# A change to a kernel

A Trainium2 kernel in raw Bass. Each change is traced through the code before it is run; then its result is given, and at the end why.

## The inputs

From the reference program:

~~~python
kernel_name = 'mk_xattn_ffn_d2_seqx_r8_5f6793'
~~~

The reference program's inputs, by name, type and shape:

~~~text
x: float32 [2, 256, 512]
ctx_4096: float32 [2, 512, 512]
mask_BxSxS2_ff0: float32 [2, 256, 512]
L0_xattn_x1_scale: float32 [1]
L0_xattn_x1_zp: float32 [1]
L0_xattn_x2_scale: float32 [1]
L0_xattn_x2_zp: float32 [1]
L0_ffn_w_gate: float32 [1376, 512]
L0_ffn_w_up: float32 [1376, 512]
L0_ffn_w_down: float32 [512, 1376]
L1_xattn_wq: float32 [512, 4096]
L1_xattn_wk: float32 [512, 1024]
L1_xattn_wv: float32 [512, 1024]
L1_xattn_wo: float32 [4096, 512]
L1_ffn_gate_w: float32 [1376, 512]
L1_ffn_up_w: float32 [1376, 512]
L1_ffn_down_w: float32 [512, 1376]
L1_ffn_gate_scale: float32 []
L1_ffn_up_scale: float32 []
L1_ffn_down_scale: float32 []
~~~

## The kernel

This version passes the check below. Parts that the changes do not touch are left out, as marked.

~~~python
from contextlib import ExitStack
import numpy as np
import concourse.bass as bass
from concourse import mybir
ALU = mybir.AluOpType
ACT = mybir.ActivationFunctionType
AX = mybir.AxisListType
F32 = mybir.dt.float32
F32R = mybir.dt.float32r
BF16 = mybir.dt.bfloat16
FP8 = mybir.dt.float8e4
U32 = mybir.dt.uint32
U16 = mybir.dt.uint16
I32 = mybir.dt.int32
P = 128
BATCH, SEQ, D, CTX = 2, 256, 512, 512
TOK = BATCH * SEQ
NT = TOK // P
KD = D // P
CTOK = BATCH * CTX
NCT = CTOK // P
NH, NKV, DH = 32, 8, 128
GROUP = NH // NKV
INTER = 1376
NI = -(-INTER // P)
IPAD = NI * P
BLK = 32
NMX = 3 * NI
MXT = 4
NFULL = NMX // MXT
NCH = NFULL + 1
CH = MXT * D
ROW_BANKS = ([4, 5, 0, 1], [4, 5, 6, 7])
POOL_ADDS = (1, 2, 3, 4)
L0_AT = 4
EXP_MASK = 0x7F800000
ROUND = 1.5 * 2.0 ** 23
NUNIT = NH * BATCH // 2
QT = SEQ // P
NTILE = 4
BIG = 3.0e38
class Tally:
    def __init__(self, sem):
        self.sem, self.n = sem, 0
    def mark(self, instruction):
        instruction.then_inc(self.sem, 1)
        self.n += 1
def after(eng, sem, value):
    if isinstance(value, int) and value <= 0:
        return
    eng.wait_ge(sem, value)
def pool_adds(i):
    return i in POOL_ADDS
def first_keys(g):
    return isinstance(g, int) and g == 0
def within(index, count):
    return not isinstance(index, int) or 0 <= index < count
def build(nc, x, ctx_rows, ctx_cols, ctx_tiles, mask, scalars, ident, rope_k, rope_q, mxw, mxw_last,
          wk, wv, wq, wo, gate_w, up_w, down_w, k_scr, v_scr, out):
    with ExitStack() as ctx:
        def sem(name):
            return ctx.enter_context(nc.semaphore(name))
        def sb(name, shape, dt, scope=ctx):
            return scope.enter_context(nc.sbuf_tensor(name, shape, dt))
        ps = ctx.enter_context(nc.psum_tensor("ps", [P, 8 * 512], F32))
        psb = ps[:].bitcast(BF16)
        def bank(n, cols=512):
            return ps[:, n * 512:n * 512 + cols]
        def query_bank(head):
            return bank(7 if isinstance(head, int) and head == 1 else 6)
        def bank16(n, cols):
            return psb[:, n * 1024:n * 1024 + cols]
        X = sb("X", [P, NT, D], F32)
        xhat = sb("xhat", [P, NT, D], F32)
        idf = sb("idf", [P, P], F32)
        idb = sb("idb", [P, P], BF16)
        ones = sb("ones", [P, P], BF16)
        sc = sb("sc", [P, 8], F32)
        sx = sb("sx", [P, 8], F32)
        stats = sb("stats", [P, NT, 6], F32)
        meanvar = sb("meanvar", [P, NT, 2], F32)
        var_eps = sb("var_eps", [P, NT], F32)
        rstd = sb("rstd", [P, NT], F32)
        newton = sb("newton", [P, NT], F32)
        with ExitStack() as a:
            ropeK = sb("ropeK", [P, 2, CTX], F32, a)
            ctxT = sb("ctxT", [P, KD, CTOK], F32, a)
            wv_sb = sb("wv_sb", [P, KD, NKV * DH], F32, a)
            wk_sb = sb("wk_sb", [P, 2, KD, DH], F32, a)
            ctt = sb("ctt", [P, 2, KD, P], F32, a)
            k_cos = sb("k_cos", [P, 2, CTX], F32, a)
            k_swp = sb("k_swp", [P, 2, CTX], F32, a)
            v_st = sb("v_st", [P, 2, 512], F32, a)
            mx_raw = sb("mx_raw", [P, 2, CH], F32, a)
            mx_m = sb("mx_m", [P, CH], BF16, a)
            mx_w = sb("mx_w", [P, 2, CH], BF16, a)
            mx_q = sb("mx_q", [P, 2, CH], BF16, a)
            mx_amax = sb("mx_amax", [P, CH // BLK], F32, a)
            mx_e = sb("mx_e", [P, 2, CH // BLK], F32, a)
            mx_r = sb("mx_r", [P, 2, CH // BLK], F32, a)
            WT = sb("WT", [P, NMX, D], BF16, a)
            q1 = sb("q1", [P, NT, D], BF16, a)
            q1T = sb("q1T", [P, KD, TOK], BF16, a)
            rs1 = sb("rs1", [P, 2, NT], F32, a)
            col = sb("col", [P, D], F32, a)
            f6_amax = sb("f6_amax", [P, 64], F32, a)
            f6_e = sb("f6_e", [P, 64], F32, a)
            f6_r = sb("f6_r", [P, 64], F32, a)
            with ExitStack() as b:
                ctx_f = sb("ctx_f", [P, NCT, D], F32, b)
                q2 = sb("q2", [P, NCT, D], BF16, b)
            with ExitStack() as b:
                silu0 = sb("silu0", [P, 2, 512], F32, b)
                int0 = sb("int0", [P, IPAD], F32, b)
                f6 = sb("f6", [P, NT * D], FP8, b)
                f6c = sb("f6c", [P, NT * D], BF16, b)
                int_q = sb("int_q", [P, 2, IPAD], BF16, b)
                int_T = sb("int_T", [P, 2, IPAD], BF16, b)
        with ExitStack() as a:
            mask_sb = sb("mask_sb", [P, NT, CTX], F32, a)
            ropeQ = sb("ropeQ", [P, 2, SEQ], F32, a)
            xt = sb("xt", [P, 2, KD, TOK], F32R, a)
            kr = sb("kr", [P, 2, CTX], F32, a)
            vr = sb("vr", [P, 2, 4, DH], F32, a)
            kt = sb("kt", [P, 2, 2, CTX], F32R, a)
            vt = sb("vt", [P, 2, 2, 4, DH], F32R, a)
            wq_raw = sb("wq_raw", [P, 2, KD, DH], F32, a)
            wq_sb = sb("wq_sb", [P, 2, 2, KD, DH], F32R, a)
            wo_raw = sb("wo_raw", [P, 2, D], F32, a)
            wo_sb = sb("wo_sb", [P, 2, 2, 2, D], F32R, a)
            oT = sb("oT", [P, 2, 2, 512], F32R, a)
            q_cos = sb("q_cos", [P, TOK], F32, a)
            q_swp = sb("q_swp", [P, TOK], F32, a)
# ... lines 134 to 149 left out
        ctxT_in = [sem(f"ctxT_in{i}") for i in range(2)]
        wv_in = [sem(f"wv_in{i}") for i in range(2)]
        rk_in = sem("rk_in")
        wk_in = [sem(f"wk_in{i}") for i in range(2)]
        ctt_in = [sem(f"ctt_in{i}") for i in range(2)]
        mx_in = [sem(f"mx_in{i}") for i in range(2)]
        consts_ready = sem("consts_ready")
        scal_step = sem("scal_step")
        ln_step = sem("ln_step")
        ln_ready = sem("ln_ready")
        quant_step = sem("quant_step")
        q1_ready, q2_ready = sem("q1_ready"), sem("q2_ready")
        q1_turned, q1T_ready = sem("q1_turned"), sem("q1T_ready")
        l0_sums = sem("l0_sums")
        l0_done = sem("l0_done")
        mxa_step, mxq_step, mx_magic, mx_added = sem("mxa_step"), sem("mxq_step"), sem("mx_magic"), sem("mx_added")
        mx_scale, mx_scaled, mx_rounded = sem("mx_scale"), sem("mx_scaled"), sem("mx_rounded")
        mx_free = sem("mx_free")
        mx_ready, mx_turned, mx_kept = sem("mx_ready"), sem("mx_turned"), sem("mx_kept")
        k_sums, k_cosed, k_swapped = sem("k_sums"), sem("k_cosed"), sem("k_swapped")
        k_sined, k_roped = sem("k_sined"), sem("k_roped")
        k_stored = [sem(f"k_stored{i}") for i in range(2)]
        v_sums, v_copied = sem("v_sums"), sem("v_copied")
        v_stored = [sem(f"v_stored{i}") for i in range(2)]
        f6_step, f6_clipped, f6_read = sem("f6_step"), sem("f6_clipped"), sem("f6_read")
        gu_sums, silu_ready, inter_ready = sem("gu_sums"), sem("silu_ready"), sem("inter_ready")
        intq_ready, intq_turned, intT_ready = sem("intq_ready"), sem("intq_turned"), sem("intT_ready")
        down_sums, ffn0_done = sem("down_sums"), sem("ffn0_done")
        xh_turned, xth_ready, xtl_ready = sem("xh_turned"), sem("xth_ready"), sem("xtl_ready")
        mask_in, rq_in = sem("mask_in"), sem("rq_in")
        dve_past_wait, pool_past_wait = sem("dve_past_wait"), sem("pool_past_wait")
        wq_in = [sem(f"wq_in{i}") for i in range(2)]
        wo_in = [sem(f"wo_in{i}") for i in range(2)]
        kr_in = [sem(f"kr_in{i}") for i in range(2)]
        vr_in = [sem(f"vr_in{i}") for i in range(2)]
        wqh_ready, wq_split = sem("wqh_ready"), sem("wq_split")
        woh_ready, wo_split = sem("woh_ready"), sem("wo_split")
        kh_ready, k_split = sem("kh_ready"), sem("k_split")
# ... lines 188 to 201 left out
        def _(sp):
            def mx_load(i, p):
                after(sp, mx_free, i - 1)
                if isinstance(i, int) and i == NFULL:
                    sp.dma_start(mx_raw[:, p, 0:D], mxw_last).then_inc(mx_in[p], 16)
                else:
                    sp.dma_start(mx_raw[:, p], mxw[bass.ds(i, 1)].rearrange("o p c -> (o p) c")).then_inc(mx_in[p], 16)
            def k_load(i, p):
                after(sp, k_sums, 2 * (i - 1))
                sp.dma_start(wk_sb[:, p], wk[bass.ds(i, 1)].rearrange("o p k c -> (o p) k c")).then_inc(wk_in[p], 16)
            def v_load(i, p):
                after(sp, v_sums, 2 * (i - 1))
                sp.dma_start(ctt[:, p], ctx_tiles[bass.ds(i, 1)].rearrange("o p k c -> (o p) k c")).then_inc(ctt_in[p], 16)
            def kv_store(i):
                for n in range(2):
                    sp.wait_ge(k_roped, 2 * i + n + 1)
                    sp.dma_start(k_scr[bass.ds(i, 1), n].rearrange("o p c -> (o p) c"), k_cos[:, n]).then_inc(k_stored[n], 16)
                for n in range(2):
                    sp.wait_ge(v_copied, 2 * i + n + 1)
                    sp.dma_start(v_scr[4 * n:4 * n + 4, :, bass.ds(i, 1)].rearrange("g p o c -> p g (o c)"),
                                 v_st[:, n].rearrange("p (g c) -> p g c", g=4)).then_inc(v_stored[n], 16)
# ... lines 223 to 233 left out
            for n in range(2):
                sp.dma_start(wv_sb[:, :, n * 512:(n + 1) * 512],
                             wv[:, n * 512:(n + 1) * 512].rearrange("(k p) c -> p k c", p=P)).then_inc(wv_in[n], 16)
            v_load(1, 1)
            sp.dma_start(ctx_f[:], ctx_rows.rearrange("(t p) d -> p t d", p=P)).then_inc(ctx_in, 16)
            def step(i, j):
                k_load(i + 2, j)
                v_load(i + 2, j)
                mx_load(i + 2, j)
                kv_store(i)
# ... lines 244 to 252 left out
            for n in range(2):
                sp.wait_ge(k_stored[n], 16 * NKV)
                sp.wait_ge(v_stored[n], 16 * NCT)
            def wq_load(h, par):
                if within(h, NH):
                    after(sp, wq_split, h - 1)
                    sp.dma_start(wq_raw[:, par], wq[bass.ds(h, 1)].rearrange("o p k c -> (o p) k c")).then_inc(wq_in[par], 16)
            def wo_load(h, par):
                if within(h, NH):
                    after(sp, wo_split, h - 1)
                    sp.dma_start(wo_raw[:, par], wo[bass.ds(h, 1)].rearrange("o p c -> (o p) c")).then_inc(wo_in[par], 16)
            def keys_load(g, b):
                if within(g, NKV):
                    after(sp, k_split, 2 * (g - 1) + b + 1)
                    sp.dma_start(kr[:, b], k_scr[bass.ds(g, 1), b].rearrange("o p c -> (o p) c")).then_inc(kr_in[b], 16)
            def values_load(g, b):
                if within(g, NKV):
                    after(sp, v_split, 2 * (g - 1) + b + 1)
                    sp.dma_start(vr[:, b], v_scr[bass.ds(g, 1), :, 4 * b:4 * b + 4].rearrange("o p t c -> (o p) t c")).then_inc(vr_in[b], 16)
            def unit(U, u, g):
                wq_load(U + 4, u % 2)
                wo_load(U, u % 2)
                if u == 1:
                    keys_load(g + 1, 0)
                if u == 2:
                    keys_load(g + 1, 1)
                    values_load(g + 1, 0)
                if u == 3:
                    values_load(g + 1, 1)
# ... lines 282 to 291 left out
            for U in range(4):
                unit(U, U, 0)
            with sp.Fori(1, NKV - 1) as g:
                for u in range(4):
                    unit(4 * g + u, u, g)
            for U in range(NUNIT - 4, NUNIT):
                unit(U, U % 4, NKV - 1)
            def ffn_load(c, p):
                if within(c, NI):
                    after(sp, fw_split, 2 * c - 2)
                    for m, w in enumerate((gate_w, up_w, down_w)):
                        sp.dma_start(ffn_raw[:, p, m], w[bass.ds(c, 1)].rearrange("o p c -> (o p) c")).then_inc(fw_in[p], 16)
            sp.wait_ge(ffn0_done, NT)
            for c in range(2):
                for m, w in enumerate((gate_w, up_w, down_w)):
                    sp.dma_start(ffn_raw[:, c, m], w[c]).then_inc(fw_in[c], 16)
            with sp.Fori(0, (NI - 3) // 2) as it:
                for j in range(2):
                    ffn_load(2 * it + 2 + j, j)
            ffn_load(NI - 1, (NI - 1) % 2)
            for t in range(NT):
                sp.wait_ge(res_ready, t + 1)
                sp.dma_start(out[t * P:(t + 1) * P, :], res[:, t]).then_inc(stored, 16)
            sp.wait_ge(stored, 16 * NT)
        @block.tensor
        def _(pe):
            mm = nc.tensor.matmul
            def turn_quantised(turn):
                for t in range(NT):
                    for k in range(KD):
                        last = nc.tensor.transpose(bank16(0, 2048).rearrange("p (k c) -> p k c", k=KD)[:, k, t * P:(t + 1) * P],
                                                   q1[:, t, k * P:(k + 1) * P], idb[:])
                last.then_inc(q1_turned, 1)
                pe.wait_ge(q1T_ready, turn + 1)
            def attention0():
                pe.wait_ge(q1_ready, 1)
                pe.wait_ge(mx_kept, L0_AT - 1)
                turn_quantised(0)
                for n, s in enumerate((k_cosed, v_copied)):
                    pe.wait_ge(s, 2 * L0_AT)
                for b in range(BATCH):
                    pe.wait_ge(q2_ready, b + 1)
                    for t in range(2 * b, 2 * b + 2):
                        for k in range(KD):
                            last = mm(bank(4 + t), q1T[:, k, t * P:(t + 1) * P], q2[:, 4 * b + k], start=(k == 0), stop=(k == KD - 1))
                    for k in range(KD):
                        last = mm(bank(2 + b), ones[:], q2[:, 4 * b + k], start=(k == 0), stop=(k == KD - 1))
                    last.then_inc(l0_sums, 1)
            def mx_turn(i, p):
                pe.wait_ge(mx_ready, i + 1)
                after(pe, mx_kept, i - 1)
                for t in range(1 if isinstance(i, int) and i == NFULL else MXT):
                    for k in range(KD):
                        last = nc.tensor.transpose(bank16(2 * p, CH)[:, t * D + k * P:t * D + (k + 1) * P],
                                                   mx_w[:, p, t * D + k * P:t * D + (k + 1) * P], idb[:])
                last.then_inc(mx_turned, 1)
            def keys(i, p, turn):
                pe.wait_ge(wk_in[p], 16 * (turn + 1))
                for b in range(2):
                    if isinstance(turn, int) and turn == 0:
                        pe.wait_ge(ctxT_in[b], 16)
                    after(pe, k_cosed, 2 * (i - 1) + b + 1)
                    for k in range(KD):
                        last = mm(bank(4 + b), wk_sb[:, p, k], ctxT[:, k, b * CTX:(b + 1) * CTX], start=(k == 0), stop=(k == KD - 1))
                    last.then_inc(k_sums, 1)
            def values(i, p, turn):
                pe.wait_ge(ctt_in[p], 16 * (turn + 1))
                for n in range(2):
                    if isinstance(turn, int) and turn == 0:
                        pe.wait_ge(wv_in[n], 16)
                    after(pe, v_copied, 2 * (i - 1) + n + 1)
                    for k in range(KD):
                        last = mm(bank(6 + n), ctt[:, p, k], wv_sb[:, k, n * 512:(n + 1) * 512], start=(k == 0), stop=(k == KD - 1))
                    last.then_inc(v_sums, 1)
            keys(0, 0, 0)
            keys(1, 1, 0)
            values(0, 0, 0)
            pe.wait_ge(consts_ready, 2)
            mx_turn(0, 0)
            values(1, 1, 0)
            for i in range(2, L0_AT):
                keys(i, i % 2, i // 2)
                values(i, i % 2, i // 2)
                mx_turn(i - 1, (i - 1) % 2)
            attention0()
            with pe.Fori(L0_AT // 2, NFULL // 2) as it:
                for j in range(2):
                    pe.wait_ge(l0_done, 2)
                    keys(2 * it + j, j, it)
                    pe.wait_ge(l0_done, NT)
                    values(2 * it + j, j, it)
                    mx_turn(2 * it + j - 1, 1 - j)
            pe.wait_ge(q1_ready, 2)
            pe.wait_ge(mx_kept, NFULL - 1)
            turn_quantised(1)
            pe.wait_ge(k_cosed, 2 * NKV)
            pe.wait_ge(v_copied, 2 * NCT)
            slices = [(0, 4), (4, 8), (8, 11)]
            def gate_up(t):
                for c, (lo, hi) in enumerate(slices):
                    n = 3 * t + c
                    after(pe, inter_ready, n - 1)
                    w = (hi - lo) * P
                    for m in range(2):
                        for k in range(KD):
                            last = mm(bank(4 + 2 * (n % 2) + m, w).rearrange("p (t c) -> p t c", c=P), q1T[:, k, t * P:(t + 1) * P],
                                      WT[:, m * NI + lo:m * NI + hi, k * P:(k + 1) * P], start=(k == 0), stop=(k == KD - 1))
                    last.then_inc(gu_sums, 1)
            def turn_inter(t):
                pe.wait_ge(intq_ready, t + 1)
                after(pe, intT_ready, t)
                for c in range(NI):
                    last = nc.tensor.transpose(bank16(0, IPAD)[:, c * P:(c + 1) * P], int_q[:, t % 2, c * P:(c + 1) * P], idb[:])
                last.then_inc(intq_turned, 1)
            def down(t):
                pe.wait_ge(intT_ready, t + 1)
                after(pe, ffn0_done, t - 1)
                for c in range(NI):
                    last = mm(bank(2 + t % 2), int_T[:, t % 2, c * P:(c + 1) * P], WT[:, 2 * NI + c], start=(c == 0), stop=(c == NI - 1))
                last.then_inc(down_sums, 1)
            gate_up(0)
# ... lines 413 to 416 left out
            turn_inter(0)
            for t in range(2, NT):
                gate_up(t)
                down(t - 2)
                turn_inter(t - 1)
            down(NT - 2)
            turn_inter(NT - 1)
            down(NT - 1)
            def turn_rows(turn, banks):
                for t in range(NT):
                    pe.wait_ge(ln_ready, 4 * turn + t + 1)
                    for k in range(KD):
                        last = nc.tensor.transpose(bank(banks[k])[:, t * P:(t + 1) * P], xhat[:, t, k * P:(k + 1) * P], idf[:])
                        if t == NT - 1:
                            last.then_inc(xh_turned, 1)
            def three(out_ap, left, right, first, final):
                mm(out_ap, left[0], right[0], start=first, stop=False)
                mm(out_ap, left[0], right[1], start=False, stop=False)
                return mm(out_ap, left[1], right[0], start=False, stop=final)
            turn_rows(2, ROW_BANKS[0])
            def score(U, u, j, g):
                if not within(U, NUNIT):
                    return
                b, n, pair, hh = u % 2, 4 * U + j, (u // 2) % 2, j // 2
                if u < 2 and j == 0:
                    pe.wait_ge(k_split, 2 * g + b + 1)
                if b == 0 and j % 2 == 0:
                    pe.wait_ge(q_split, U + hh + 1)
                after(pe, exps, n - 1)
                cols = slice(b * SEQ + (j % 2) * P, b * SEQ + (j % 2) * P + P)
                three(bank(j % 2), [qt[:, pair, hh, s, cols] for s in range(2)], [kt[:, s, b] for s in range(2)],
                      True, True).then_inc(scores, 1)
            def turn_probs(U, u, j):
                V, v, i = (U, u, j - 3) if j == 3 else (U - 1, (u - 1) % 4, j + 1)
                if not within(V, NUNIT):
                    return
                n = 4 * V + i
                pe.wait_ge(probs, n + 1)
                after(pe, p_split, n - 1)
                for k in range(4):
                    last = nc.tensor.transpose(bank(2 + i % 2)[:, k * P:(k + 1) * P], prob[:, i, k * P:(k + 1) * P], idf[:])
                last.then_inc(p_turned, 1)
            def weigh(U, u, j, g):
                V, v, k = (U - 1, (u - 1) % 4, 0) if j == 3 else (U - 2, (u - 2) % 4, j + 1)
                if not within(V, NUNIT):
                    return
                b = v % 2
                if k == 0:
                    pe.wait_ge(p_split, 4 * V + 4)
                    after(pe, o_split, V - 1)
                    if v < 2:
                        pe.wait_ge(v_split, 2 * (g if u > 0 else g - 1) + b + 1)
                last = three(bank(4 + v % 2), [vt[:, s, b, k] for s in range(2)], [pT[:, v % 2, s, k] for s in range(2)],
                             k == 0, k == 3)
# ... lines 471 to 503 left out
            def unit(U, u, g):
                for j in range(4):
                    if j % 2 == 1:
                        project(U, u, j)
                    score(U, u, j, g)
                    turn_probs(U, u, j)
                    weigh(U, u, j, g)
                    query(U, u, j)
                    if j % 2 == 0:
                        project(U, u, j)
# ... lines 514 to 522 left out
            def gate_up1(c, p):
                pe.wait_ge(fw_split, 2 * c + 1)
                after(pe, int1_ready, c - 1)
                for m, done in ((0, g1_sums), (1, u1_sums)):
                    for k in range(KD):
                        if isinstance(c, int) and c == 0 and m == 0:
                            pe.wait_ge(xtl_ready, KD + k + 1)
                        last = three(bank(2 * m + p), [fw[:, p, m, s, k * P:(k + 1) * P] for s in range(2)],
                                     [xt_again[:, s, k] for s in range(2)], k == 0, k == KD - 1)
                    last.then_inc(done, 1)
            def down1(c, p):
                pe.wait_ge(fw_split, 2 * c + 2)
                pe.wait_ge(int1_split, c + 1)
                for t in range(NT):
                    last = three(bank(4 + t), [int1s[:, p, s, t * P:(t + 1) * P] for s in range(2)],
                                 [fw[:, p, 2, s] for s in range(2)], isinstance(c, int) and c == 0, isinstance(c, int) and c == NI - 1)
                    last.then_inc(d1_sums, 1)
            gate_up1(0, 0)
            gate_up1(1, 1)
            down1(0, 0)
            with pe.Fori(1, (NI - 1) // 2) as it:
                gate_up1(2 * it, 0)
                down1(2 * it - 1, 1)
                gate_up1(2 * it + 1, 1)
                down1(2 * it, 0)
            gate_up1(NI - 1, 0)
            down1(NI - 2, 1)
            down1(NI - 1, 0)
        @block.scalar
        def _(act):
            copy = nc.scalar.copy
            def keep_quantised(turn):
                act.wait_ge(q1_turned, turn + 1)
                copy(q1T[:].rearrange("p k c -> p (k c)"), bank16(0, 2048)).then_inc(q1T_ready, 1)
            def swap(i):
                for b in range(2):
                    act.wait_ge(k_sums, 2 * i + b + 1)
                    after(act, k_roped, 2 * (i - 1) + b + 1)
                    copy(k_swp[0:64, b], ps[64:128, (4 + b) * 512:(5 + b) * 512])
                    copy(k_swp[64:128, b], ps[0:64, (4 + b) * 512:(5 + b) * 512]).then_inc(k_swapped, 1)
            def copy_values(i):
                for n in range(2):
                    act.wait_ge(v_sums, 2 * i + n + 1)
                    after(act, v_stored[n], 16 * i)
                    copy(v_st[:, n], bank(6 + n)).then_inc(v_copied, 1)
            def mx_keep(i, p):
                act.wait_ge(mx_turned, i + 1)
                n = 1 if isinstance(i, int) and i == NFULL else MXT
                copy(WT[:, bass.ds(MXT * i, n)].rearrange("p t c -> p (t c)"), bank16(2 * p, n * D)).then_inc(mx_kept, 1)
            swap(0)
            swap(1)
            copy_values(0)
            mx_keep(0, 0)
            copy_values(1)
            for i in range(2, L0_AT):
                swap(i)
                copy_values(i)
                mx_keep(i - 1, (i - 1) % 2)
            keep_quantised(0)
            with act.Fori(L0_AT // 2, NFULL // 2) as it:
                for j in range(2):
                    swap(2 * it + j)
                    copy_values(2 * it + j)
                    mx_keep(2 * it + j - 1, 1 - j)
            keep_quantised(1)
            widths = [512, 512, 384]
            def silu(t):
                for c, w in enumerate(widths):
                    n = 3 * t + c
                    act.wait_ge(gu_sums, n + 1)
                    after(act, inter_ready, n - 1)
                    nc.scalar.activation(silu0[:, n % 2, 0:w], bank(4 + 2 * (n % 2), w), ACT.Silu).then_inc(silu_ready, 1)
            def keep_inter(t):
                act.wait_ge(intq_turned, t + 1)
                after(act, down_sums, t - 1)
                copy(int_T[:, t % 2], bank16(0, IPAD)).then_inc(intT_ready, 1)
            silu(0)
            mx_keep(NFULL - 1, 1)
# ... lines 601 to 606 left out
            keep_inter(NT - 1)
            def rows_high(turn, dst):
                for k in range(KD):
                    act.wait_ge(xh_turned, 4 * turn + k + 1)
                    copy(dst[:, 0, k], bank(ROW_BANKS[turn][k])).then_inc(xth_ready, 1)
            act.wait_ge(kr_in[0], 16)
            copy(kt[:, 0, 0], kr[:, 0]).then_inc(kh_ready, 1)
            act.wait_ge(kr_in[1], 16)
            copy(kt[:, 0, 1], kr[:, 1]).then_inc(kh_ready, 1)
            nc.scalar.activation(rsum[:, 0:1], sc[:, 0:1], ACT.Exp, scale=0.0)
            rows_high(0, xt)
            def exponent(U, u, j):
                if not within(U, NUNIT):
                    return
                n = 4 * U + j
                act.wait_ge(rowmax, n + 1)
                after(act, p_turned, n - 3)
                after(act, probs, n - 3)
                nc.scalar.activation(prob[:, j], bank(j % 2), ACT.Exp, bias=nmax[:, j:j + 1], scale=-1.0,
                                     accum_out=rsum[:, j:j + 1]).then_inc(exps, 1)
            def probs_high(U, u, j):
                V, v, i = (U, u, j - 3) if j == 3 else (U - 1, (u - 1) % 4, j + 1)
                if not within(V, NUNIT):
                    return
                n = 4 * V + i
                act.wait_ge(p_turned, n + 1)
                if i == 0:
                    after(act, pv_sums, V - 1)
                copy(pT[:, v % 2, 0, :, i * P:(i + 1) * P], bank(2 + i % 2).rearrange("p (k c) -> p k c", k=4)).then_inc(ph_ready, 1)
            def unit(U, u, g):
                for j in range(4):
                    if j == 0 and within(U + 2, NH):
                        H = U + 2
                        act.wait_ge(q_sums, H + 1)
                        after(act, q_roped, H)
                        copy(q_swp[0:64], query_bank(H)[64:128])
                        copy(q_swp[64:128], query_bank(H)[0:64]).then_inc(q_swapped, 1)
                    if j == 3 and within(U - 2, NUNIT):
                        V = U - 2
                        act.wait_ge(pv_sums, V + 1)
                        after(act, proj_sums, 2 * V - 2)
                        copy(oT[:, u % 2, 0], bank(4 + u % 2)).then_inc(oh_ready, 1)
                    probs_high(U, u, j)
                    exponent(U, u, j)
                    if j == 2 and within(U + 2, NH):
                        H, par = U + 2, (u + 2) % 4
                        act.wait_ge(q_roped, H + 1)
                        after(act, scores, 4 * U - 4 if u % 2 == 0 else 4 * U)
                        copy(qt[:, par // 2, par % 2, 0], q_cos[:]).then_inc(qh_ready, 1)
                    if j == 1 and u == 3 and not first_keys(g + 1) and within(g + 1, NKV):
                        act.wait_ge(kr_in[0], 16 * (g + 2))
                        after(act, scores, 4 * U)
                        copy(kt[:, 0, 0], kr[:, 0]).then_inc(kh_ready, 1)
                    if j == 1 and u == 0 and not first_keys(g) and within(g, NKV):
                        act.wait_ge(kr_in[1], 16 * (g + 1))
                        after(act, scores, 4 * U)
                        copy(kt[:, 0, 1], kr[:, 1]).then_inc(kh_ready, 1)
                    if j == 3 and u < 2 and within(g, NKV):
                        act.wait_ge(vr_in[u], 16 * (g + 1))
                        after(act, pv_sums, U - 1)
                        copy(vt[:, 0, u], vr[:, u]).then_inc(vh_ready, 1)
            for U in range(-3, 4):
                unit(U, U % 4, U // 4)
# ... lines 670 to 674 left out
            def silu_slice(c, p):
                act.wait_ge(g1_sums, c + 1)
                after(act, int1_ready, c - 1)
                nc.scalar.activation(silu1[:, p], bank(p), ACT.Silu, scale=sc[:, 4:5]).then_inc(silu1_ready, 1)
            def inter_high(c, p):
                act.wait_ge(int1_ready, c + 1)
                after(act, u1_sums, c + 1)
                copy(int1s[:, p, 0], int1[:, p]).then_inc(int1h_ready, 1)
            rows_high(1, xt_again)
            silu_slice(0, 0)
# ... lines 685 to 691 left out
        def _(pool):
# ... lines 693 to 696 left out
            def width(i):
                return D if isinstance(i, int) and i == NFULL else CH
            def scale_in(i, p):
                pool.wait_ge(mx_scale, i + 1)
                n = width(i)
                tt(blocks(mx_raw[:, p, 0:n]), blocks(mx_raw[:, p, 0:n]), over(mx_r[:, p, 0:n // BLK], n // BLK), ALU.mult).then_inc(mx_scaled, 1)
            def add_magic(i, p):
                if not pool_adds(i):
                    return
                pool.wait_ge(mx_magic, i + 1)
                n = width(i)
                tt(mx_raw[:, p, 0:n], mx_raw[:, p, 0:n], mx_m[:, 0:n], ALU.add).then_inc(mx_added, 1)
            def scale_out(i, p):
                pool.wait_ge(mx_rounded, i + 1)
                after(pool, mx_turned, i - 1)
                n = width(i)
                tt(blocks(mx_w[:, p, 0:n]), blocks(mx_q[:, p, 0:n]), over(mx_e[:, p, 0:n // BLK], n // BLK), ALU.mult).then_inc(mx_ready, 1)
            def fp6_out(dst, n, turn, done):
                pool.wait_ge(f6_clipped, turn + 1)
                tt(blocks(dst), blocks(f6c[:, 0:n]), over(f6_e[:, 0:n // BLK], n // BLK), ALU.mult).then_inc(done, 1)
            def key_sine(i):
                for b in range(2):
                    pool.wait_ge(k_swapped, 2 * i + b + 1)
                    tt(k_swp[:, b], k_swp[:, b], ropeK[:, 1], ALU.mult).then_inc(k_sined, 1)
            def key_rotate(i):
                for b in range(2):
                    pool.wait_ge(k_cosed, 2 * i + b + 1)
                    pool.wait_ge(k_sined, 2 * i + b + 1)
                    tt(k_cos[:, b], k_cos[:, b], k_swp[:, b], ALU.add).then_inc(k_roped, 1)
# ... lines 726 to 745 left out
            def split(high, low, raw, h_done, l_done, count):
                pool.sem_inc(pool_past_wait, 1)
                nc.gpsimd.tensor_scalar(high, raw, 1.0, 1.0, ALU.mult, ALU.mult).then_inc(h_done, 1)
                pool.wait_ge(h_done, count)
                tt(low, raw, high.bitcast(F32), ALU.subtract).then_inc(l_done, 1)
            def unit(U, u, g):
                for j in range(4):
# ... lines 753 to 782 left out
            for U in range(NUNIT - 4, NUNIT + 3):
                unit(U, U % 4, U // 4)
            def split_gate_up(c, p, turn):
                pool.wait_ge(fw_in[p], 48 * (turn + 1))
                after(pool, u1_sums, c - 1)
                pool.sem_inc(pool_past_wait, 1)
                for m in range(2):
                    nc.gpsimd.tensor_scalar(fw[:, p, m, 0], ffn_raw[:, p, m], 1.0, 1.0, ALU.mult, ALU.mult).then_inc(fwh_ready, 1)
                pool.wait_ge(fwh_ready, 3 * c + 2)
                tt(fw[:, p, 0:2, 1], ffn_raw[:, p, 0:2], fw[:, p, 0:2, 0].bitcast(F32), ALU.subtract).then_inc(fw_split, 1)
            def split_down(c, p):
                after(pool, d1_sums, NT * (c - 1))
                pool.sem_inc(pool_past_wait, 1)
                nc.gpsimd.tensor_scalar(fw[:, p, 2, 0], ffn_raw[:, p, 2], 1.0, 1.0, ALU.mult, ALU.mult).then_inc(fwh_ready, 1)
                pool.wait_ge(fwh_ready, 3 * c + 3)
                tt(fw[:, p, 2, 1], ffn_raw[:, p, 2], fw[:, p, 2, 0].bitcast(F32), ALU.subtract).then_inc(fw_split, 1)
            pool.wait_ge(pv_sums, NUNIT)
            split_gate_up(0, 0, 0)
# ... lines 801 to 810 left out
        def _(dve):
# ... lines 812 to 815 left out
            def chain(tally, instruction):
                tally.mark(instruction)
                dve.wait_ge(tally.sem, tally.n)
            def row_stats(t):
                ln.mark(nc.vector.bn_stats(stats[:, t], X[:, t]))
            def normalise(lo, hi):
# ... lines 822 to 832 left out
                for t in range(lo, hi):
                    ts(xhat[:, t], X[:, t], meanvar[:, t, 0:1], rstd[:, t:t + 1], ALU.subtract, ALU.mult).then_inc(ln_ready, 1)
            def layernorm():
                for t in range(NT):
                    row_stats(t)
                normalise(0, NT)
            def rows(ap):
                return ap.rearrange("p t d -> p (t d)")
            def fake_quant(dst, src, inv, zero, done):
                chain(quant, ts(src, src, inv, zero, ALU.mult, ALU.add))
                chain(quant, ts(src, src, 0.0, 255.0, ALU.max, ALU.min))
                ts(dst, src, ROUND, ROUND + 128.0, ALU.add, ALU.subtract).then_inc(done, 1)
            def quantise_rows():
                dve.wait_ge(x_in, 16)
                layernorm()
                dve.wait_ge(sc_in, 16)
                scal.mark(nc.vector.reciprocal(sx[:, 0:1], sc[:, 0:1]))
                scal.mark(nc.vector.reciprocal(sx[:, 1:2], sc[:, 2:3]))
                scal.mark(ts(sx[:, 2:3], sc[:, 1:2], -1.0, 128.0, ALU.mult, ALU.add))
                chain(scal, ts(sx[:, 3:4], sc[:, 3:4], -1.0, 128.0, ALU.mult, ALU.add))
                scal.mark(tt(sx[:, 4:5], sc[:, 0:1], sc[:, 2:3], ALU.mult))
                chain(scal, ts(sx[:, 5:6], sx[:, 3:4], float(D), None, ALU.mult))
                dve.wait_ge(ln_ready, NT)
                fake_quant(rows(q1[:]), rows(xhat[:]), sx[:, 0:1], sc[:, 1:2], q1_ready)
            def quantise_context(b):
                dve.wait_ge(ctx_in, 16)
                fake_quant(rows(q2[:, 4 * b:4 * b + 4]), rows(ctx_f[:, 4 * b:4 * b + 4]), sx[:, 1:2], sc[:, 3:4], q2_ready)
            def sum_rows():
                dve.wait_ge(q1_ready, 1)
                chain(quant, nc.vector.tensor_reduce(rs1[:, 0], q1[:], AX.X, ALU.add))
                chain(quant, ts(rs1[:, 1], rs1[:, 0], sx[:, 3:4], None, ALU.mult))
            def attention0():
                for b in range(BATCH):
                    dve.wait_ge(l0_sums, b + 1)
                    chain(quant, ts(col[:], bank(2 + b), sx[:, 5:6], sx[:, 2:3], ALU.add, ALU.mult))
                    for t in range(2 * b, 2 * b + 2):
                        quant.mark(stt(xhat[:, t], bank(4 + t), rs1[:, 1, t:t + 1], col[:], ALU.add, ALU.add))
                    dve.wait_ge(quant_step, quant.n)
                    for t in range(2 * b, 2 * b + 2):
                        stt(X[:, t], xhat[:, t], sx[:, 4:5], X[:, t], ALU.mult, ALU.add).then_inc(l0_done, 1)
                dve.wait_ge(l0_done, NT)
            def width(i):
                return D if isinstance(i, int) and i == NFULL else CH
            def mx_exponents(i, p, turn):
                n = width(i)
                m = n // BLK
                dve.wait_ge(mx_in[p], 16 * (turn + 1))
                after(dve, mx_ready, i - 1)
                nc.vector.tensor_reduce(mx_amax[:, 0:m], blocks(mx_raw[:, p, 0:n]), AX.X, ALU.max, apply_absolute_value=True).then_inc(mxa_step, 1)
                dve.wait_ge(mxa_step, 3 * i + 1)
                ts(mx_amax[:, 0:m], mx_amax[:, 0:m], 2.0 ** -100, None, ALU.max).then_inc(mxa_step, 1)
                dve.wait_ge(mxa_step, 3 * i + 2)
                ts(mx_e[:, p, 0:m].bitcast(U32), mx_amax[:, 0:m].bitcast(U32), EXP_MASK, None, ALU.bitwise_and).then_inc(mxa_step, 1)
                dve.wait_ge(mxa_step, 3 * i + 3)
                ts(mx_r[:, p, 0:m].bitcast(I32), mx_e[:, p, 0:m].bitcast(I32), -1.0, float(0x7F000000), ALU.mult, ALU.add).then_inc(mx_scale, 1)
            def mx_round(i, p, between):
                n = width(i)
                v = mx_raw[:, p, 0:n]
                dve.wait_ge(mx_scaled, i + 1)
                high = v.bitcast(U16).rearrange("p (n h) -> p n h", h=2)[:, :, 1]
                ts(mx_m[:, 0:n].bitcast(U16), high, EXP_MASK >> 16, None, ALU.bitwise_and).then_inc(mxq_step, 1)
                dve.wait_ge(mxq_step, i + 1)
                ts(mx_m[:, 0:n], mx_m[:, 0:n], 0.25, ROUND / 2.0, ALU.max, ALU.mult).then_inc(mx_magic, 1)
                between()
                if not pool_adds(i):
                    dve.wait_ge(mx_magic, i + 1)
                    tt(v, v, mx_m[:, 0:n], ALU.add).then_inc(mx_added, 1)
                dve.wait_ge(mx_added, i + 1)
                tt(mx_q[:, p, 0:n], v, mx_m[:, 0:n], ALU.subtract).then_inc(mx_free, 1)
                dve.wait_ge(mx_free, i + 1)
                ts(mx_q[:, p, 0:n], mx_q[:, p, 0:n], 1.5, -1.5, ALU.min, ALU.max).then_inc(mx_rounded, 1)
            def key_cosine(i):
                for b in range(2):
                    dve.wait_ge(k_swapped, 2 * i + b + 1)
                    after(dve, k_stored[b], 16 * i)
                    tt(k_cos[:, b], bank(4 + b), ropeK[:, 0], ALU.mult).then_inc(k_cosed, 1)
            def fp6(src, n):
                m = n // BLK
                chain(f6s, nc.vector.tensor_reduce(f6_amax[:, 0:m], blocks(src), AX.X, ALU.max, apply_absolute_value=True))
                chain(f6s, ts(f6_amax[:, 0:m], f6_amax[:, 0:m], 2.0 ** -100, None, ALU.max))
                chain(f6s, ts(f6_amax[:, 0:m].bitcast(U32), f6_amax[:, 0:m].bitcast(U32), EXP_MASK, None, ALU.bitwise_and))
                chain(f6s, ts(f6_r[:, 0:m].bitcast(I32), f6_amax[:, 0:m].bitcast(I32), -1.0, float(0x7F000000), ALU.mult, ALU.add))
                chain(f6s, ts(f6_r[:, 0:m], f6_r[:, 0:m], 2.0 ** -4, None, ALU.mult))
                chain(f6s, tt(blocks(f6[:, 0:n]), blocks(src), over(f6_r[:, 0:m], m), ALU.mult, saturate=False))
            def fp6_clip(n, earlier):
                m = n // BLK
                for s, count in earlier:
                    after(dve, s, count)
                ts(f6_e[:, 0:m], f6_amax[:, 0:m], 2.0 ** 4, None, ALU.mult)
                ts(f6c[:, 0:n], f6[:, 0:n], 7.5 / 64, -7.5 / 64, ALU.min, ALU.max).then_inc(f6_clipped, 1)
            def round_chunk(i):
                mx_round(i, i % 2, lambda: mx_exponents(i + 1, (i + 1) % 2, (i + 1) // 2))
            quantise_rows()
            mx_exponents(0, 0, 0)
            dve.wait_ge(rk_in, 16)
            dve.wait_ge(id_in, 16)
            nc.vector.tensor_copy(idb[:], idf[:]).then_inc(consts_ready, 1)
            for i in range(NFULL - 1):
                key_cosine(i)
                round_chunk(i)
                if i == 1:
                    quantise_context(0)
                if i == 2:
                    quantise_context(1)
                    sum_rows()
                if i == L0_AT - 1:
                    attention0()
                if i == L0_AT:
                    layernorm()
                if i == L0_AT + 1:
                    dve.wait_ge(ln_ready, 2 * NT)
                    fp6(rows(xhat[:]), NT * D)
                    fp6_clip(NT * D, [])
            round_chunk(NFULL - 1)
            key_cosine(NFULL - 1)
            mx_round(NFULL, 0, lambda: None)
            bounds = [(0, 512), (512, 1024), (1024, IPAD)]
            def inter(t):
                for c, (lo, hi) in enumerate(bounds):
                    n = 3 * t + c
                    dve.wait_ge(silu_ready, n + 1)
                    tt(int0[:, lo:hi], silu0[:, n % 2, 0:hi - lo], bank(5 + 2 * (n % 2), hi - lo), ALU.mult).then_inc(inter_ready, 1)
                dve.wait_ge(inter_ready, 3 * t + 3)
                fp6(int0[:], IPAD)
                fp6_clip(IPAD, [(q1_ready, 2), (intq_ready, t)])
            def add_down(t):
                dve.wait_ge(down_sums, t + 1)
                tt(X[:, t], bank(2 + t % 2), X[:, t], ALU.add).then_inc(ffn0_done, 1)
            inter(0)
            inter(1)
# ... lines 963 to 973 left out
            normalise(NT - 1, NT)
            def rows_low(turn, dst):
                for k in range(KD):
                    dve.wait_ge(xth_ready, 4 * turn + k + 1)
                    tt(dst[:, 1, k], bank(ROW_BANKS[turn][k]), dst[:, 0, k].bitcast(F32), ALU.subtract).then_inc(xtl_ready, 1)
            rows_low(0, xt)
            for b in range(BATCH):
                dve.wait_ge(kh_ready, b + 1)
                tt(kt[:, 1, b], kr[:, b], kt[:, 0, b].bitcast(F32), ALU.subtract).then_inc(k_split, 1)
            dve.wait_ge(mask_in, 16)
            def unit(U, u, g):
                for j in range(4):
# ... lines 986 to 994 left out
                    if j == 3 and within(U - 2, NUNIT):
                        dve.wait_ge(oh_ready, U - 1)
                        tt(oT[:, u % 2, 1], bank(4 + u % 2), oT[:, u % 2, 0].bitcast(F32), ALU.subtract).then_inc(o_split, 1)
                    if within(U, NUNIT):
                        n = 4 * U + j
# ... lines 1000 to 1009 left out
                    if within(V, NUNIT):
                        dve.wait_ge(ph_ready, 4 * V + i + 1)
                        tt(pT[:, v % 2, 1, :, i * P:(i + 1) * P], bank(2 + i % 2).rearrange("p (k c) -> p k c", k=4),
                           pT[:, v % 2, 0, :, i * P:(i + 1) * P].bitcast(F32), ALU.subtract).then_inc(p_split, 1)
                    if j == 0 and within(U + 2, NH):
                        H = U + 2
# ... lines 1016 to 1025 left out
                    if j == 2 and within(U + 2, NH):
                        par = (u + 2) % 4
                        dve.wait_ge(qh_ready, U + 3)
                        tt(qt[:, par // 2, par % 2, 1], q_cos[:], qt[:, par // 2, par % 2, 0].bitcast(F32), ALU.subtract).then_inc(q_split, 1)
                    if j == 2 and u in (3, 0) and not first_keys(g + 1 if u == 3 else g) and within(g + 1 if u == 3 else g, NKV):
                        b = 0 if u == 3 else 1
                        dve.wait_ge(kh_ready, 2 * (g + 1) + 1 if u == 3 else 2 * g + 2)
                        tt(kt[:, 1, b], kr[:, b], kt[:, 0, b].bitcast(F32), ALU.subtract).then_inc(k_split, 1)
                    if j == 0 and u in (1, 2) and within(g, NKV):
                        b = u - 1
                        dve.wait_ge(vh_ready, 2 * g + b + 1)
                        tt(vt[:, 1, b], vr[:, b], vt[:, 0, b].bitcast(F32), ALU.subtract).then_inc(v_split, 1)
            for U in range(-3, 4):
                unit(U, U % 4, U // 4)
# ... lines 1040 to 1044 left out
            def inter1(c, p):
                dve.wait_ge(silu1_ready, c + 1)
                dve.wait_ge(u1_sums, c + 1)
                stt(int1[:, p], bank(2 + p), sc[:, 5:6], silu1[:, p], ALU.mult, ALU.mult).then_inc(int1_ready, 1)
                dve.wait_ge(int1h_ready, c + 1)
                tt(int1s[:, p, 1], int1[:, p], int1s[:, p, 0].bitcast(F32), ALU.subtract).then_inc(int1_split, 1)
            dve.wait_ge(proj_added, 2 * NUNIT)
            row_stats(NT - 1)
# ... lines 1053 to 1061 left out
def rope_tables(length, factor):
    inv = (1.0 / 10000.0 ** (np.arange(0, DH, 2, dtype=np.float32) / DH)).astype(np.float32)
    angle = np.arange(length, dtype=np.float32)[None, :] * inv[:, None]
    cos, sin = np.cos(angle), np.sin(angle)
    table = np.stack([np.concatenate([cos, cos]), np.concatenate([-sin, sin])], axis=1)
    return np.ascontiguousarray((table * factor).astype(np.float32))
def kernel(x, ctx_4096, mask_BxSxS2_ff0, L0_xattn_x1_scale, L0_xattn_x1_zp, L0_xattn_x2_scale, L0_xattn_x2_zp,
# ... lines 1069 to 1073 left out
    def pad(w, rows):
        return np.concatenate([w, np.zeros((rows - w.shape[0], w.shape[1]), w.dtype)])
    def slices(w):
        k, n = w.shape
        return w.reshape(k // P, P, n // P, P).transpose(2, 1, 0, 3)
# ... lines 1079 to 1109 left out
    args = [nc.dram_tensor(k, v.shape, mybir.dt.from_np(v.dtype), kind="ExternalInput").ap() for k, v in arrays.items()]
    k_scr = nc.dram_tensor("k_scr", (NKV, BATCH, P, CTX), F32, kind="Internal").ap()
    v_scr = nc.dram_tensor("v_scr", (NKV, P, NCT, DH), F32, kind="Internal").ap()
    out = nc.dram_tensor("out", (TOK, D), F32, kind="ExternalOutput").ap()
# ... lines 1114 to 1117 left out
~~~

## The check

Each version is built for the chip and then run in the instruction-level simulator with its race detector on. The run must end, and the outputs must be finite and agree with the reference within bounds. A version can fail by a data race, a semaphore race, a deadlock, NaN or inf, wrong values, a read of memory that it has not written, or a refusal by the build. The simulator fills memory that was never written with NaN and refuses most reads of bytes that still belong to an earlier tile. The race detector takes semaphore waits and drains, with what follows from them, as order. Queue order serves between TensorE's matmuls and transposes, except in the row-tile case below; on another engine it does not order a compute instruction's write after an earlier compute instruction's read, whatever the distance. It also counts as data races, when nothing orders them, two engines on one PSUM bank and 32-partition quadrant, reads included; two matmuls from different row tiles of one tiling mode into one bank and quadrant; and two Pool instructions in which different Q7 cores both read or both write the same 16 partitions, the cores being counted from each operand's start partition. A wait on an engine's compute instruction covers its earlier compute instructions. Most reads of SBUF or PSUM bytes last written under another tensor's name are refused, padding included.

## Change 1, to the kernel above

~~~diff
--- before.py
+++ after.py
@@ -87,6 +87,10 @@
             ctxT = sb("ctxT", [P, KD, CTOK], F32, a)
             wv_sb = sb("wv_sb", [P, KD, NKV * DH], F32, a)
             wk_sb = sb("wk_sb", [P, 2, KD, DH], F32, a)
+            wv_high = sb("wv_high", [P, KD, NKV * DH], F32R, a)
+            wv_low = sb("wv_low", [P, KD, NKV * DH], F32R, a)
+            ctt_high = sb("ctt_high", [P, KD, P], F32R, a)
+            ctt_low = sb("ctt_low", [P, KD, P], F32R, a)
             ctt = sb("ctt", [P, 2, KD, P], F32, a)
             k_cos = sb("k_cos", [P, 2, CTX], F32, a)
             k_swp = sb("k_swp", [P, 2, CTX], F32, a)
@@ -108,14 +112,14 @@
             f6_r = sb("f6_r", [P, 64], F32, a)
             with ExitStack() as b:
                 ctx_f = sb("ctx_f", [P, NCT, D], F32, b)
-                q2 = sb("q2", [P, NCT, D], BF16, b)
+                q2 = WT[:, NMX - 1 - NCT:NMX - 1]
             with ExitStack() as b:
                 silu0 = sb("silu0", [P, 2, 512], F32, b)
                 int0 = sb("int0", [P, IPAD], F32, b)
                 f6 = sb("f6", [P, NT * D], FP8, b)
                 f6c = sb("f6c", [P, NT * D], BF16, b)
-                int_q = sb("int_q", [P, 2, IPAD], BF16, b)
-                int_T = sb("int_T", [P, 2, IPAD], BF16, b)
+                int_q = mx_raw[:].bitcast(BF16)[:, 0, 0:2 * IPAD].rearrange("p (n c) -> p n c", n=2)
+                int_T = mx_raw[:].bitcast(BF16)[:, 1, 0:2 * IPAD].rearrange("p (n c) -> p n c", n=2)
         with ExitStack() as a:
             mask_sb = sb("mask_sb", [P, NT, CTX], F32, a)
             ropeQ = sb("ropeQ", [P, 2, SEQ], F32, a)
@@ -169,6 +173,8 @@
         k_sums, k_cosed, k_swapped = sem("k_sums"), sem("k_cosed"), sem("k_swapped")
         k_sined, k_roped = sem("k_sined"), sem("k_roped")
         k_stored = [sem(f"k_stored{i}") for i in range(2)]
+        wvh_ready, wv_split = sem("wvh_ready"), sem("wv_split")
+        ctth_ready, ctt_split = sem("ctth_ready"), sem("ctt_split")
         v_sums, v_copied = sem("v_sums"), sem("v_copied")
         v_stored = [sem(f"v_stored{i}") for i in range(2)]
         f6_step, f6_clipped, f6_read = sem("f6_step"), sem("f6_clipped"), sem("f6_read")
@@ -316,6 +322,10 @@
         @block.tensor
         def _(pe):
             mm = nc.tensor.matmul
+            def three(out_ap, left, right, first, final):
+                mm(out_ap, left[0], right[0], start=first, stop=False)
+                mm(out_ap, left[0], right[1], start=False, stop=False)
+                return mm(out_ap, left[1], right[0], start=False, stop=final)
             def turn_quantised(turn):
                 for t in range(NT):
                     for k in range(KD):
@@ -355,13 +365,22 @@
                         last = mm(bank(4 + b), wk_sb[:, p, k], ctxT[:, k, b * CTX:(b + 1) * CTX], start=(k == 0), stop=(k == KD - 1))
                     last.then_inc(k_sums, 1)
             def values(i, p, turn):
-                pe.wait_ge(ctt_in[p], 16 * (turn + 1))
+                if isinstance(i, int) and i < 2:
+                    pe.wait_ge(ctt_in[p], 16)
+                else:
+                    pe.wait_ge(wv_split, 2)
+                    pe.wait_ge(ctt_split, i - 1)
                 for n in range(2):
                     if isinstance(turn, int) and turn == 0:
                         pe.wait_ge(wv_in[n], 16)
                     after(pe, v_copied, 2 * (i - 1) + n + 1)
+                    cols = slice(n * 512, (n + 1) * 512)
                     for k in range(KD):
-                        last = mm(bank(6 + n), ctt[:, p, k], wv_sb[:, k, n * 512:(n + 1) * 512], start=(k == 0), stop=(k == KD - 1))
+                        if isinstance(i, int) and i < 2:
+                            last = mm(bank(6 + n), ctt[:, p, k], wv_sb[:, k, cols], start=(k == 0), stop=(k == KD - 1))
+                        else:
+                            last = three(bank(6 + n), (ctt_high[:, k], ctt_low[:, k]),
+                                         (wv_high[:, k, cols], wv_low[:, k, cols]), k == 0, k == KD - 1)
                     last.then_inc(v_sums, 1)
             keys(0, 0, 0)
             keys(1, 1, 0)
@@ -429,10 +448,6 @@
                         last = nc.tensor.transpose(bank(banks[k])[:, t * P:(t + 1) * P], xhat[:, t, k * P:(k + 1) * P], idf[:])
                         if t == NT - 1:
                             last.then_inc(xh_turned, 1)
-            def three(out_ap, left, right, first, final):
-                mm(out_ap, left[0], right[0], start=first, stop=False)
-                mm(out_ap, left[0], right[1], start=False, stop=False)
-                return mm(out_ap, left[1], right[0], start=False, stop=final)
             turn_rows(2, ROW_BANKS[0])
             def score(U, u, j, g):
                 if not within(U, NUNIT):
@@ -565,6 +580,14 @@
                     act.wait_ge(v_sums, 2 * i + n + 1)
                     after(act, v_stored[n], 16 * i)
                     copy(v_st[:, n], bank(6 + n)).then_inc(v_copied, 1)
+            def value_weights_high():
+                for n in range(2):
+                    act.wait_ge(wv_in[n], 16)
+                    copy(wv_high[:, :, n * 512:(n + 1) * 512], wv_sb[:, :, n * 512:(n + 1) * 512]).then_inc(wvh_ready, 1)
+            def context_high(i, p, turn):
+                act.wait_ge(ctt_in[p], 16 * (turn + 1))
+                act.wait_ge(v_sums, 2 * i)
+                copy(ctt_high[:], ctt[:, p]).then_inc(ctth_ready, 1)
             def mx_keep(i, p):
                 act.wait_ge(mx_turned, i + 1)
                 n = 1 if isinstance(i, int) and i == NFULL else MXT
@@ -573,14 +596,17 @@
             swap(1)
             copy_values(0)
             mx_keep(0, 0)
+            value_weights_high()
             copy_values(1)
             for i in range(2, L0_AT):
+                context_high(i, i % 2, i // 2)
                 swap(i)
                 copy_values(i)
                 mx_keep(i - 1, (i - 1) % 2)
             keep_quantised(0)
             with act.Fori(L0_AT // 2, NFULL // 2) as it:
                 for j in range(2):
+                    context_high(2 * it + j, j, it)
                     swap(2 * it + j)
                     copy_values(2 * it + j)
                     mx_keep(2 * it + j - 1, 1 - j)
@@ -901,6 +927,15 @@
                 tt(mx_q[:, p, 0:n], v, mx_m[:, 0:n], ALU.subtract).then_inc(mx_free, 1)
                 dve.wait_ge(mx_free, i + 1)
                 ts(mx_q[:, p, 0:n], mx_q[:, p, 0:n], 1.5, -1.5, ALU.min, ALU.max).then_inc(mx_rounded, 1)
+            def value_weights_low():
+                dve.wait_ge(v_sums, 4)
+                for n in range(2):
+                    cols = slice(n * 512, (n + 1) * 512)
+                    dve.wait_ge(wvh_ready, n + 1)
+                    tt(wv_low[:, :, cols], wv_sb[:, :, cols], wv_high[:, :, cols].bitcast(F32), ALU.subtract).then_inc(wv_split, 1)
+            def context_low(i, p):
+                dve.wait_ge(ctth_ready, i - 1)
+                tt(ctt_low[:], ctt[:, p], ctt_high[:].bitcast(F32), ALU.subtract).then_inc(ctt_split, 1)
             def key_cosine(i):
                 for b in range(2):
                     dve.wait_ge(k_swapped, 2 * i + b + 1)
@@ -928,9 +963,12 @@
             dve.wait_ge(id_in, 16)
             nc.vector.tensor_copy(idb[:], idf[:]).then_inc(consts_ready, 1)
             for i in range(NFULL - 1):
+                if i >= 2:
+                    context_low(i, i % 2)
                 key_cosine(i)
                 round_chunk(i)
                 if i == 1:
+                    value_weights_low()
                     quantise_context(0)
                 if i == 2:
                     quantise_context(1)
@@ -944,6 +982,7 @@
                     fp6(rows(xhat[:]), NT * D)
                     fp6_clip(NT * D, [])
             round_chunk(NFULL - 1)
+            context_low(NFULL - 1, 1)
             key_cosine(NFULL - 1)
             mx_round(NFULL, 0, lambda: None)
             bounds = [(0, 512), (512, 1024), (1024, IPAD)]
~~~

### Trace

1. Hunks in order.
 - Four F32R tensors: wv_high, wv_low, ctt_high, ctt_low.
 - q2 becomes WT[:, 24:32] (NMX=33, NCT=8); int_q and int_T become bf16 views of mx_raw halves 0 and 1.
 - Semaphores wvh_ready, wv_split, ctth_ready, ctt_split.
 - `three` moves up in the PE block.
 - PE values: i<2 keeps fp32; i>=2 waits wv_split and ctt_split and runs three F32R products into banks 6, 7.
 - ACT gains value_weights_high and context_high.
 - DVE gains value_weights_low (after round 1) and context_low (i=2..6, then 7 after round_chunk(7)).

2. Space, in bytes per partition.
 - Outer tensors: X 8192, xhat 8192, idf/idb/ones 1024, the rest 240, so 17648.
 - First scope: ropeK 4096, ctxT 16384, wv_sb 16384, wk_sb 4096, wv_high and wv_low 32768, ctt_high and ctt_low 4096, giving 77824. With ctt, k_cos, k_swp, v_st (16384): 94208. With mx_raw 16384: 110592; mx_m, mx_w, mx_q 20480: 131072; amax/e/r 1280: 132352; WT 33792: 166144; q1, q1T 8192: 174336; rs1 32, col 2048, f6_* 768: 177184.
 - Inner scopes: ctx_f 16384, or silu0+int0+f6+f6c = 4096+5632+2048+4096 = 15872. Peak 17648+177184+16384 = 211216.
 - The Trainium skill's SBUF page gives about 208 KiB usable, about 212,800. About 1,600 bytes remain, enough for small rounding of the 16-byte tensors. Fits.

3. Is q2 in WT overwritten before its last read? Chunks 6 and 7 write rows 24..31 through mx_keep. PE reads q2 in attention0, before mx_turn(3). mx_keep(6) waits mx_turned 7, which PE raises well after those matmuls. DVE writes q2 at i=1 and i=2, and PE waits q2_ready. The name is WT throughout, and all of q2 is written before it is read. Closed by `act.wait_ge(mx_turned, i + 1)`.

4. Do int_q and int_T collide with mx_raw chunks? The bitcast half has 4096 bf16 and 2*IPAD=2816 fit. Chunk 8 uses half 0; DVE reads it in mx_round(8), waits mx_free, then runs inter(0). Pool's first int_q write waits f6_clipped, raised after that. Chunk 7 in half 1 is finished earlier. ACT writes int_T after intq_turned, which follows intq_ready. The last DMA into each half was awaited by DVE through mx_in. All 1408 columns of each buffer are written before the read. Closed.

5. ctt_high and ctt_low are single buffers. Does reuse race?
 - i=2: ACT waits ctt_in[0]>=32 and v_sums>=4, copies, ctth_ready=1. DVE waits 1, subtracts, ctt_split=1. PE waits ctt_split>=1 and wv_split>=2.
 - i=3: ACT waits v_sums>=6, so PE values(2) is done; it had waited ctt_split 1, so DVE's read of ctt_high is done too. DVE writes ctt_low only after ctth_ready 2, which carries v_sums 6.
 - i=4 (it=2): ctt_in[0]>=48, v_sums>=8, count 3. i=7: ctt_in[1]>=64, v_sums>=14, ctth_ready 6, ctt_split 6.
 - Reload: v_load(i+2) waits v_sums 2(i+1), so values(i) and hence both ACT and DVE reads of ctt are over. DVE's read follows the DMA through ACT's wait. PE no longer waits ctt_in for i>=2, but it does not read ctt there. No race, and no later ctt_in increment can satisfy an earlier wait.

6. wv_high/wv_low: ACT waits wv_in[n] 16, DVE waits wvh_ready n+1, PE waits wv_split 2. Nothing rewrites them. The F32R outputs of copy and subtract are the same form as rows_high and rows_low. high*high + high*low + low*high keeps the product close to fp32. start is True only at k=0's first product, so each bank's group opens once, matching the Trainium skill's PSUM rule on first_mm.

7. Deadlock at the first trips? DVE at i=1 waits v_sums 4 after round_chunk(1). PE values(1) needs v_copied 1, 2 and mx_turn(0), whose mx_ready 1 comes from round 0. ACT runs copy_values(0), mx_keep(0), the weight copies (waiting only for DMA), then copy_values(1). Round 1 needs chunk 2: SP step(0) waits k_sums 2, v_sums 2, mx_free 1. None needs values(2). Closes.

8. Middle: context_low(i) waits for ACT past mx_keep(i-2) and PE past values(i-1). The following key_cosine(i) already waits k_swapped 2i+1, which sits behind exactly those in ACT and PE order. What is added is the ctt load, and its wait is v_sums 2(i-1). At i=3, DVE attention0 needs PE values(3), whose ctt_split 2 is raised at the top of i=3. At i=4, PE waits l0_done and DVE has already finished attention0.

9. Last trip: values(7) now waits for DVE after round_chunk(7). Does round_chunk(7) need values(7)? mx_exponents(8) waits mx_ready 7, from scale_out(6), which waits mx_turned 5. PE raises 6 by mx_turn(5), after values(6). mx_free 7 for chunk 8's load comes from round 6. mx_turned 7 follows values(7), but it is needed only by scale_out(8). Pool's printed waits give no cycle; its order in lines 726-745 is left out.

10. Moved addresses against the second scope (offsets from its start): kr/vr 26624-34816 over wv_sb; kt/vt to 51200; wq_raw and wq_sb over wv_high/wv_low; wo_sb 67584-83968 over wv_low, ctt and k_cos. The printed k_stored and v_stored waits stand before the printed key and value loads; final v_stored carries values(7) and thus every new reader. q_swp over mx_raw is written only after a query, which needs all of FFN0. WT now sits at 132352-166144. ACT's early Exp into rsum runs while PE may still read WT rows 22..32 at 154880-166144. rsum's allocation is left out. If qt, prob and pT have the sizes their indexing suggests, it would lie near 153600, below those rows; this cannot be confirmed.

11. Banks: ACT's and DVE's new work is SBUF only; banks 6 and 7 keep `after(pe, v_copied, ...)`. DVE's two inputs both start at partition 0. No conflict.

12. Weighing: no printed line yields a fault. The riskiest new access is the single ctt_high/ctt_low pair, closed by `act.wait_ge(v_sums, 2 * i)` together with the ctt_split wait. The remaining doubts are the shifted layout against unseen allocations and the margin of about 1,600 bytes. The forecast is that it passes.

Verdict before the run: it passes the check (chance of passing: 77 in 100).

### Result

The version passed the check.

## Why change 1 passed

A near version failed with a data race:

~~~text
RaceCondition: Single-core race (core 0)
WRITE(kr) without proper synchronization with prior op WRITE(wv_sb) which is Activation instruction #74, but this WRITE is only synchronized with Activation instructions through #70. The current op is SDMA packets on HWDGE queue of SP (qSPDynamicHW) engines 0,1,2,3,4,5,6,7,8,9,10,11,12,13,14,15 (#71 on engine 0).
Prior Instruction I-2637 : ACT TensorCopy wait:S[intq_turned]>=1 out=[dt.bfloat16@wv_sb_set+4096:[[8192, 128], [1, 1408]]] in=[dt.bfloat16@ps_set:[[8192, 128], [1, 1408]]]  update:S[intT_ready]++1
[cut]
~~~

From that version to this one:

~~~diff
--- before.py
+++ after.py
@@ -119,6 +119,6 @@
                 f6 = sb("f6", [P, NT * D], FP8, b)
                 f6c = sb("f6c", [P, NT * D], BF16, b)
-                int_q = wv_sb[:].bitcast(BF16)[:, 0:2, 0:IPAD]
-                int_T = wv_sb[:].bitcast(BF16)[:, 2:4, 0:IPAD]
+                int_q = mx_raw[:].bitcast(BF16)[:, 0, 0:2 * IPAD].rearrange("p (n c) -> p n c", n=2)
+                int_T = mx_raw[:].bitcast(BF16)[:, 1, 0:2 * IPAD].rearrange("p (n c) -> p n c", n=2)
         with ExitStack() as a:
             mask_sb = sb("mask_sb", [P, NT, CTX], F32, a)
~~~

The easiest break was where the FFN0 buffers were placed.

`int_T = mx_raw[:].bitcast(BF16)[:, 1, ...]` keeps ACT's late writes away from SP's early loads. From the scope start, `mx_raw` spans bytes 94208–110592. The printed second-scope tensors put `kr` at 26624–30720, `vr` at 30720–34816 and `wq_raw` and `wo_raw` below 67584, so none of those DMA destinations reaches it. `q_swp`, at 94208–96256, does overlap `int_q`, but ACT writes it only after `q_sums`.

The near version put `int_T` in `wv_sb` (20480–36864). The message's +4096 bf16 elements is byte 8192, so slot 0 starts at 28672, inside `kr`. SP's loads follow `sp.wait_ge(k_stored[n], 16 * NKV)` and `sp.wait_ge(v_stored[n], 16 * NCT)`. Those cover the K/V work but not ACT's later `intq_turned` copy. The message reports the DMA as synchronized only through Activation #70, while the write is #74; which wait carries it as far as #70 is not printed.

The deciding rule comes from the message: a write over reused bytes must be ordered after the last earlier write there. Before the change, `int_T` had its own allocation.

The new `ctt_high` and `ctt_low` are ordered by `act.wait_ge(v_sums, 2 * i)`, `ctth_ready` and `ctt_split`; `wv_high` and `wv_low` are ordered by `wvh_ready` and `wv_split`.

On a chip. No chip run of this version is shown, and a pass in the simulator leaves that open.

The trace in hindsight. The forecast was right. Step 10 came nearest: it placed `kr`/`vr` over `wv_sb` and `q_swp` over `mx_raw`. It did not say that early SP loads must miss the new `int_q` and `int_T`.

Step 10, "thus every new reader": true of the `wv_*` and `ctt_*` readers. FFN0's accesses to `int_q` and `int_T` come after `values(7)`, and `v_stored` does not carry them.

Step 9, "needed only by scale_out(8)": `mx_keep(6)` also waits for `mx_turned` 7, as step 3 says. No cycle follows.

Step 4 (Pool's `int_q` write), step 9 (Pool order) and step 10 (query order, `rsum` near 153600) rest on left-out lines or a guess. The pass settles the space, deadlock and `rsum` doubts for this build and the simulator.

To carry over. When a late-phase buffer becomes a view of an earlier tensor, compute which next-scope tensors share its bytes, and check that each early DMA into them waits for the late phase's last access as well as for the old tensor's own users.
